# A change to a kernel

A Trainium2 kernel in raw Bass. Each change is traced through the code before it is run; then its result is given, and at the end why.

## The inputs

From the reference program:

~~~python
kernel_name = 'mk_xattn_ffn_d2_seqx_r2_c4c0eb'
~~~

The reference program's inputs, by name, type and shape:

~~~text
x: float32 [8, 512, 512]
ctx_768: float32 [8, 77, 384]
mask_1x1xSxS2_bk0: bool [1, 1, 512, 77]
mask_BxS2_bf1: bool [8, 77]
L0_xattn_ln_gamma: float32 [512]
L0_xattn_ln_beta: float32 [512]
L0_xattn_Wq: float32 [512, 1024]
L0_xattn_Wkv: float32 [384, 2048]
L0_xattn_Wo: float32 [1024, 512]
L0_xattn_bo: float32 [512]
L0_ffn_fast_b: float32 [16, 16]
L0_ffn_w_fc: float32 [2048, 512]
L0_ffn_w_proj: float32 [512, 2048]
L0_ffn_u: float32 [2048, 16]
L0_ffn_v: float32 [16, 512]
L0_ffn_gate: float32 []
L1_xattn_Wq: float32 [512, 512]
L1_xattn_Wk: float32 [384, 512]
L1_xattn_Wv: float32 [384, 512]
L1_xattn_Wo: float32 [512, 512]
L1_ffn_w1: float32 [2048, 512]
L1_ffn_conv_w: float32 [2048, 1, 3]
L1_ffn_conv_b: float32 [2048]
L1_ffn_w2: float32 [512, 2048]
~~~

## The kernel

This version passes the check below. Parts that the changes do not touch are left out, as marked.

~~~python
from contextlib import ExitStack
import concourse.bass as bass
from concourse import mybir
ALU = mybir.AluOpType
ACT = mybir.ActivationFunctionType
AX_X = mybir.AxisListType.X
F32 = mybir.dt.float32
F16 = mybir.dt.float16
BF16 = mybir.dt.bfloat16
U8 = mybir.dt.uint8
RMAX = bass.bass_isa.ReduceOp.max
RADD = bass.bass_isa.ReduceOp.add
P = 128
NSEQ, SEQ, DM = 8, 512, 512
NT = SEQ // P
KC = DM // P
NKEY, DCTX = 77, 384
CC = DCTX // P
NH = 16
# ... lines 20 to 31 left out
    def __init__(self, sem, name, lead, body, last, after=None):
        groups = sorted({g for _, g in lead + body + last})
        self.computed = after.computed if after else {g: sem(f"{name}_computed_{g}") for g in groups}
        self.evacuated = after.evacuated if after else {g: sem(f"{name}_evacuated_{g}") for g in groups}
# ... lines 36 to 40 left out
    def group(self, product):
        return next(g for x in ("body", "lead", "last") for n, g in self.lists[x] if n == product)
    def before(self, part, b, product):
        names = [n for n, _ in self.lists[part]]
        at = names.index(product)
        g = self.lists[part][at][1]
        k = sum(1 for _, x in self.lists[part][:at] if x == g)
        return self.base[g] + k if part == "lead" else self.start(b, g) + k
    def start(self, b, g):
        return self.base[g] + self.n_lead[g] + b * self.n_body[g]
    def wait_free(self, eng, part, b, product):
        n = self.before(part, b, product)
        if not (isinstance(n, int) and n == 0):
            eng.wait_ge(self.evacuated[self.group(product)], n)
    def wait_computed(self, eng, part, b, product):
        eng.wait_ge(self.computed[self.group(product)], self.before(part, b, product) + 1)
    def wait_evacuated(self, eng, part, b, product):
        eng.wait_ge(self.evacuated[self.group(product)], self.before(part, b, product) + 1)
# ... lines 59 to 76 left out
def program(nc, d, out):
    ctx = ExitStack()
    with ctx:
        def sem(name):
            return ctx.enter_context(nc.semaphore(name))
        W_BYTES, WORK_BYTES = 57344, 78080
        x_sb = ctx.enter_context(nc.sbuf_tensor("x_sb", [P, NSEQ * NT, DM], F32))
        w_mem = ctx.enter_context(nc.sbuf_tensor("w_mem", [P, W_BYTES // 2], F16))
        work_mem = ctx.enter_context(nc.sbuf_tensor("work_mem", [P, WORK_BYTES // 2], F16))
        ctxT = ctx.enter_context(nc.sbuf_tensor("ctxT", [P, 2, CC, NSEQ * NKEY], F16))
        id16 = ctx.enter_context(nc.sbuf_tensor("id16", [P, P], F16))
        idbf = ctx.enter_context(nc.sbuf_tensor("idbf", [P, P], BF16))
        id32 = ctx.enter_context(nc.sbuf_tensor("id32", [P, P], F32))
        ones = ctx.enter_context(nc.sbuf_tensor("ones", [P, P], F32))
        onebf = ctx.enter_context(nc.sbuf_tensor("onebf", [1, P], BF16))
        neghalf = ctx.enter_context(nc.sbuf_tensor("neghalf", [P, NT], F32))
        epsilon = ctx.enter_context(nc.sbuf_tensor("epsilon", [P, NT], F32))
        consts = ctx.enter_context(nc.sbuf_tensor("consts", [P, 96], F32))
        psum = ctx.enter_context(nc.psum_tensor("psum", [P, 8, 512], F32))
# ... lines 96 to 102 left out
        def bank16(i, n=1):
            return psum[:, i:i + n, :].rearrange("p b n -> p (b n)").bitcast(F16)\
                .rearrange("p (j n) -> p j n", n=P)
# ... lines 106 to 127 left out
        def prepare_attention(L, D, first):
            INNER = NH * D
            OC = INNER // P
            sp_w, sp_r = weights(), work()
            wq = sp_w.cut([2, KC, INNER], F16)
            wkv = sp_w.cut([2, CC, 2 * INNER], F16)
            wo = sp_w.cut([2, OC, DM], F16)
# ... lines 135 to 140 left out
            am, top, rec = (consts[:, base + 5 * i:base + 5 * i + 5] for i in range(3))
            qbias = consts[:, base + 15:base + 23]
            sc_exp, sc_out = consts[:, base + 23:base + 24], consts[:, base + 24:base + 25]
            name = f"prep_att{L}"
            got, scaled, tops, all_tops, recs, unit, hi, bias_mm, consts_done = (
# ... lines 146 to 149 left out
            def flat(ap):
# ... lines 151 to 235 left out
        norm_sems = [sem(f"norm_{n}") for n in ("stats", "meanvar", "rstd_step", "rstd", "xn", "xh", "xl")]
        norm_counts = {"sequences": 0, "steps": 0, "rstds": 0}
        class Norm:
# ... lines 239 to 255 left out
            def statistics(self, dve, b):
                c = b + self.seqs
                for t in range(NT):
                    dve.bn_stats(self.stats[:, t, :], x_sb[:, b * NT + t, :]).then_inc(self.stats_done, 1)
                dve.wait_ge(self.stats_done, c * NT + NT)
                dve.memset(self.holder, 0.0)
                for t in range(NT):
                    dve.bn_aggr(self.mv[:, t, :], self.stats[:, t, :]).then_inc(self.mv_done, 1)
            def rstds(self, pool, b):
                c, n = b + self.seqs, 0
                rstds = self.rstds0 + b * self.per_rstds
# ... lines 267 to 282 left out
                pool.wait_ge(self.rstd_done, rstds + 1)
# ... lines 284 to 286 left out
            def normalise(self, dve, b, t):
                earlier(dve, self.xl_done, b + self.seqs, NT, t, 2)
                self.wait_rstd(dve, b)
                dve.tensor_scalar(self.xn[:, t % 2, :], x_sb[:, b * NT + t, :], self.mv[:, t, 0:1],
                                  self.rstd[:, t:t + 1], ALU.subtract, ALU.mult).then_inc(self.xn_done, 1)
            def hi(self, act, b, t):
                act.wait_ge(self.xn_done, (b + self.seqs) * NT + t + 1)
                act.activation(self.xh[:, t, :], self.xn[:, t % 2, :], ACT.Copy).then_inc(self.xh_done, 1)
            def lo(self, dve, b, t):
                dve.wait_ge(self.xh_done, (b + self.seqs) * NT + t + 1)
                dve.tensor_tensor(self.xl[:, t, :], self.xn[:, t % 2, :], self.xh[:, t, :],
                                  ALU.subtract).then_inc(self.xl_done, 1)
            def pair(self, dve, b, t):
# ... lines 300 to 302 left out
                self.lo(dve, b, t + 1)
            def turn(self, pe, b, t, into):
                pe.wait_ge(self.xl_done, (b + self.seqs) * NT + t + 1)
                for half, src in enumerate((self.xh, self.xl)):
                    for k in range(KC):
                        last = pe.transpose(into[:, half * KC + k, :], src[:, t, k * P:(k + 1) * P], id16[:])
                return last
        att_sems = [sem(f"att_{n}") for n in ("k_hi", "v_hi", "q_hi", "max", "exp", "e_hi", "e_lo", "reciprocal",
                                              "o_hi", "o_lo", "bo_added")]
        att_plans = []
        def attention(L, D, w, lead_mask):
            INNER = NH * D
            OC = INNER // P
            HPG = P // D
            GPB = 4 // HPG
            NU = 2 * NT
            OW = D + 1
            s = work()
            norm = Norm(s, double=(L == 0))
            kbd = s.cut([2, OC, HPG, NKEY], F16)
            v = s.cut([2, NH, OW], F16)
            q = s.cut([2, OC, SEQ], F16)
            xT = s.cut([2 * KC, SEQ], F16)
            e = s.cut([8, NKEY], F32)
            eh, el = s.cut([8, NKEY], F16), s.cut([8, NKEY], F16)
            eT = s.cut([2, 8, P], F16)
            mx, rinv = s.cut([8], F32), s.cut([8], F32)
            o = s.cut([8, D], F32)
            oh, ol = s.cut([8, D], F16), s.cut([8, D], F16)
            oT = s.cut([2, OC, P], F16)
            khi, vhi, qhi, smax, sexp, split_hi, ssplit, rec, ohi, olo, bo_added = att_sems
# ... lines 334 to 365 stand in the diff
                        for wi, xi in first3:
# ... lines 367 to 376 stand in the diff
                        for wi, xi in first3:
                            for c in range(CC):
                                last = pe.matmul(psum[0:NKEY, 2 + i, :], ctxT[:, xi, c, bass.ds(b * NKEY, NKEY)],
                                                 wkv[:, wi, c, INNER + i * 512:INNER + (i + 1) * 512],
# ... lines 381 to 485 stand in the diff
                        last = act.activation(kbd[rows, 0, :, h, :].rearrange("p (a j) k -> p a j k", j=4),
# ... lines 487 to 537 stand in the diff
                            kbd[rows, 1, :, h, :].rearrange("p (a j) k -> p a j k", j=4),
# ... lines 539 to 566 stand in the diff
                            mv = mx.rearrange("p (a h) -> p a h", a=2)
                            dve.tensor_reduce(mv, sv, AX_X, ALU.max).then_inc(smax, 1)
                            dve.wait_ge(ssplit, (b + B0) * NU + n)
                            dve.wait_ge(smax, (b + B0) * NU + n + 1)
# ... lines 571 to 620 stand in the diff
                pass
            for en, f in zip(ENGINES, (nothing, gpsimd, scalar, vector, tensor)):
                parts[en].append(f)
        tail = work()
        tail.at = WORK_BYTES - 12544
        bo_nan, maskb = tail.cut([NT, DM], F32), tail.cut([NT, 4 * NKEY], BF16)
        def prepare_mask():
            s = tail
            m8 = s.cut([NT, NKEY], U8)
            mf = s.cut([NT, NKEY], F32)
            anyk, ranyk = s.cut([NT], F32), s.cut([NT], F32)
            mask_in, steps = sem("mask_in"), sem("mask_steps")
            def sync(sp):
                sp.dma_start(m8, d["mask0"].rearrange("(t p) k -> p t k", p=P)).then_inc(mask_in, 16)
            def vector(dve):
                n = [0]
                def step(ins):
# ... lines 638 to 643 left out
                step(dve.reciprocal(ranyk, anyk))
                step(dve.tensor_tensor(anyk, anyk, ranyk, ALU.mult))
                step(dve.tensor_scalar(anyk, anyk, 1.0, None, ALU.subtract))
                for t in range(NT - 1, -1, -1):
                    step(dve.tensor_scalar(bo_nan[:, t, :], bo_nan[:, 0, :], anyk[:, t:t + 1], None, ALU.add))
                step(dve.tensor_scalar(mf, mf, 1.0, -MASKED, ALU.subtract, ALU.mult))
# ... lines 650 to 654 left out
        def prepare_ffn0():
# ... lines 656 to 678 left out
            sums, scale, rscale = (small.cut([MH + KC], F32) for _ in range(3))
            bound, bsum = small.cut([MH], F32), small.cut([MH], F32)
            one = small.cut([16], F32)
            av, rav, gabs, bmax, btop, G, rG2, gav, g2 = (one[:, i:i + 1] for i in range(9))
            hid_scale = consts[:, 66:66 + MH]
            got, summed, steps, fc_ready, pj_ready, fc_turned, fc_stored, pj_turned, pj_stored, small_mm, v_top, \
                v_all, b_top, b_all, diag_done, bcast, d2_done, bcast2, u_mm, gate_abs = (sem(f"prep_ffn0_{n}") for n in (
# ... lines 686 to 689 left out
            def sync(sp):
                for dst, src in ((raw_fc, d["w_fc"].rearrange("(m p) n -> p m n", p=P)),
# ... lines 692 to 695 left out
                    sp.dma_start(dst, src).then_inc(got, 16)
# ... lines 697 to 838 left out
        def ffn0(w):
            s = work()
            norm = Norm(s, double=False)
            xT = s.cut([2 * KC, SEQ], F16)
# ... lines 843 to 856 left out
                def turn(part, b, seq):
                    for i, pr in enumerate(("xt01", "xt23")):
                        plan.wait_free(pe, part, b, pr)
                        for t in (2 * i, 2 * i + 1):
                            last = norm.turn(pe, seq, t, bank16(t % 2))
                        last.then_inc(plan.computed["x"], 1)
# ... lines 863 to 897 left out
                def store_x(part, b):
                    for i, pr in enumerate(("xt01", "xt23")):
                        plan.wait_computed(act, part, b, pr)
                        for t in (2 * i, 2 * i + 1):
                            last = act.activation(xT[:, :, t * P:(t + 1) * P], bank16(t % 2), ACT.Copy)
                        last.then_inc(plan.evacuated["x"], 1)
# ... lines 904 to 955 left out
                def body(part, b):
                    if part == "body":
                        norm.rstds(pool, b + 1)
                    for t in range(NT):
                        plan.wait_evacuated(pool, part, b, f"out{t}")
                        xt = x_sb[:, b * NT + t, :]
                        pool.tensor_tensor(xt, xt, tmp[:, t, :], ALU.add).then_inc(added, 1)
# ... lines 963 to 1035 left out
        def ffn1(w):
# ... lines 1037 to 1078 left out
                def turn_x(seq, t, ahead):
                    if t >= 2 or not isinstance(ahead, int) or ahead:
                        pe.wait_ge(misc_free, ahead + max(0, t - 1))
                    pe.wait_ge(xl_done, seq * NT + t + 1)
                    for half, src in enumerate((xh, xl)):
                        for k in range(KC):
                            last = pe.transpose(bank16(6 + t % 2)[:, half * KC + k, :], src[:, t, k * P:(k + 1) * P], id16[:])
                    last.then_inc(misc_done, 1)
# ... lines 1087 to 1142 left out
            def scalar(act):
                def round_up(seq):
                    act.wait_ge(sx_done, seq + 1)
                    for t in range(NT):
                        act.activation(xn[:, t, :], xn[:, t, :], ACT.Identity, bias=w["roundc"],
                                       scale=sx[:, t:t + 1]).then_inc(x_up, 1)
                def hi(seq, t):
                    act.wait_ge(xd_done, seq * NT + t + 1)
                    act.activation(xh[:, t, :], xn[:, t, :], ACT.Copy).then_inc(xh_done, 1)
                def store_x(use, t):
                    act.wait_ge(misc_done, use + 1)
                    act.activation(xT[:, :, t * P:(t + 1) * P], bank16(6 + t % 2), ACT.Copy).then_inc(misc_free, 1)
                def body(part, b):
                    for n in range(STEPS):
# ... lines 1157 to 1162 left out
                        if n < MH:
                            act.wait_ge(fc_done, b * MH + n + 1)
                            ring(act, silu, b, n, YC)
                            act.activation(yc[:, n % YC, :], psum[:, n % FB, :], ACT.Identity,
                                           bias=cb[:, n:n + 1], scale=cw[:, n, 1:2]).then_inc(conv1, 1)
                            if n in by_pool:
                                i = by_pool.index(n)
                                earlier(act, added, b, len(by_pool), i, LB)
                                act.activation(lb[:, i % LB, 0:SEQ - 1], psum[:, n % FB, 0:SEQ - 1], ACT.Copy,
                                               scale=cw[:, n, 0:1]).then_inc(left, 1)
# ... lines 1173 to 1194 left out
            def vector(dve):
# ... lines 1196 to 1255 left out
                def add_to_x(b, t0):
                    for t in (t0, t0 + 1):
                        dve.wait_ge(out_done, (b - 1) * NT + t + 1)
                        xt = x_sb[:, (b - 1) * NT + t, :]
# ... lines 1260 to 1263 left out
                def body(part, b):
                    for n in range(STEPS):
                        if 1 <= n <= MH:
# ... lines 1267 to 1269 left out
                            else:
                                dve.wait_ge(conv2, b * len(by_dve) + by_dve.index(m) + 1)
                            c = yc[:, m % YC, 0:SEQ - 1]
                            dve.scalar_tensor_tensor(out=c, in0=psum[:, m % FB, 1:SEQ], scalar=cw[:, m, 2:3],
                                                     in1=c, op0=ALU.mult, op1=ALU.add).then_inc(conv3, 1)
# ... lines 1275 to 1297 left out
                        if n in by_dve:
                            dve.wait_ge(conv1, b * MH + n + 1)
                            c = yc[:, n % YC, 1:SEQ]
                            dve.scalar_tensor_tensor(out=c, in0=psum[:, n % FB, 0:SEQ - 1], scalar=cw[:, n, 0:1],
                                                     in1=c, op0=ALU.mult, op1=ALU.add).then_inc(conv2, 1)
# ... lines 1303 to 1320 left out
            def gpsimd(pool):
                def lo(seq, t):
                    pool.wait_ge(xh_done, seq * NT + t + 1)
                    pool.tensor_tensor(xl[:, t, :], xn[:, t, :], xh[:, t, :], ALU.subtract).then_inc(xl_done, 1)
# ... lines 1325 to 1330 left out
                def body(part, b):
                    for n in range(STEPS):
                        if n in by_pool:
# ... lines 1334 to 1336 left out
                            pool.tensor_tensor(c, c, lb[:, i % LB, 0:SEQ - 1], ALU.add).then_inc(added, 1)
# ... lines 1338 to 1341 left out
                        if part != "last":
                            if n == STATS + 1:
                                norm.rstds(pool, b + 1)
                            if LO <= n < LO + NT:
                                lo(b + 1, n - LO)
                norm.rstds(pool, 0)
                for t in range(NT):
                    lo(0, t)
# ... lines 1350 to 1355 left out
            def sync(sp):
                for b in range(NSEQ):
                    sp.wait_ge(out_free, (b + 1) * NT)
                    sp.dma_start(out[b].rearrange("(t p) n -> p t n", p=P),
                                 x_sb[:, b * NT:(b + 1) * NT, :]).then_inc(stored, 16)
                sp.wait_ge(stored, 16 * NSEQ)
            for en, f in zip(ENGINES, (sync, gpsimd, scalar, vector, tensor)):
                parts[en].append(f)
        stored = sem("stored")
        meets = [0]
        met = sem("met")
        def meet():
            meets[0] += 1
            n = len(ENGINES) * meets[0]
            for e in ENGINES:
                def one(eng, n=n):
                    eng.drain().then_inc(met, 1)
                    eng.wait_ge(met, n)
# ... lines 1374 to 1401 stand in the diff
                                 x_sb[:, b * NT:(b + 1) * NT, :]).then_inc(stored, 16)
                sp.wait_ge(stored, 16 * NSEQ)
            parts["sync"].append(store)
        block = ctx.enter_context(nc.Block())
        @block.sync
        def _(sp):
            for f in parts["sync"]:
                f(sp)
        @block.gpsimd
        def _(pool):
            for f in parts["gpsimd"]:
                f(pool)
        @block.scalar
        def _(act):
            for f in parts["scalar"]:
                f(act)
        @block.vector
        def _(dve):
# ... lines 1420 to 1422 left out
        def _(pe):
# ... lines 1424 to 1456 left out
~~~

## The check

Each version is built for the chip and then run in the instruction-level simulator with its race detector on. The run must end, and the outputs must be finite and agree with the reference within bounds. A version can fail by a data race, a semaphore race, a deadlock, NaN or inf, wrong values, a read of memory that it has not written, or a refusal by the build. The simulator fills memory that was never written with NaN and refuses most reads of bytes that still belong to an earlier tile.

## Change 1, to the kernel above

~~~diff
--- before.py
+++ after.py
@@ -334,32 +334,45 @@
             cleared = sem(f"att{L}_cleared")
             B0 = 0 if L == 0 else NSEQ
             Q0 = 0 if L == 0 else NSEQ * att_plans[0][1]
-            xts = [("xt01", "g0"), ("xt23", "g1")]
-            head = [("k", "g0"), ("v", "g1")] + [(f"q{p}", "g2" if p % 2 == 0 else "g3") for p in range(OC // 2)]
-            rest = []
-            for n in range(NU + 4):
+            QP = OC // 2
+            SLOTS = NU + 5
+            q_group = ["g0", "g0", "g2", "g0"] if QP == 4 else ["g0", "g2"]
+            bank_of = {"g0": 0, "g2": 4}
+            q_slot = [9, 10, 11, 12] if QP == 4 else [9, 11]
+            x_slot = [3, 4, 5, 7]
+            x_tiles = [(f"xt{t}", "g4") for t in range(NT)]
+            head = [("k", "g0")] + [(f"q{p}", q_group[p]) for p in range(QP)]
+            def products(n, nxt):
+                x = []
                 if n < NU:
-                    rest.append((f"S{n}", "g0"))
+                    x.append((f"S{n}", "g0"))
+                if n == 0:
+                    x.append(("v", "g1"))
+                if nxt and n == NU:
+                    x.append(("k", "g0"))
+                if nxt and n in q_slot:
+                    x.append((f"q{q_slot.index(n)}", q_group[q_slot.index(n)]))
+                if n >= 6 and n % 2 == 0:
+                    x.append((f"WO{(n - 6) // 2}", "g4"))
+                if 2 <= n <= NU + 1:
+                    x.append((f"PV{n - 2}", "g2"))
+                if 4 <= n <= NU + 3:
+                    x.append((f"OT{n - 4}", "g3"))
+                if nxt and n in x_slot:
+                    x.append((f"xt{x_slot.index(n)}", "g4"))
                 if 1 <= n <= NU:
-                    rest.append((f"T{n - 1}", "g1"))
-                if n >= 5 and (n - 5) % 2 == 0:
-                    rest.append((f"WO{(n - 5) // 2}", "g4"))
-                if 2 <= n <= NU + 1:
-                    rest.append((f"PV{n - 2}", "g2"))
-                if 3 <= n <= NU + 2:
-                    rest.append((f"OT{n - 3}", "g3"))
-            plan = Plan(sem, "att", xts, head + xts + rest, head + rest, after=att_plans[0][0] if L else None)
-            att_plans.append((plan, OC // 2))
+                    x.append((f"T{n - 1}", "g1"))
+                return x
+            plan = Plan(sem, "att", x_tiles + head, [x for n in range(SLOTS) for x in products(n, True)],
+                        [x for n in range(SLOTS) for x in products(n, False)], after=att_plans[0][0] if L else None)
+            att_plans.append((plan, QP))
             wq, wkv, wo = w["wq"], w["wkv"], w["wo"]
             first3 = ((0, 0), (0, 1), (1, 0))
             def tensor(pe):
-                def turn(part, b, seq):
-                    for i, pr in enumerate(("xt01", "xt23")):
-                        plan.wait_free(pe, part, b, pr)
-                        for t in (2 * i, 2 * i + 1):
-                            last = norm.turn(pe, seq, t, bank16(2 * i + t % 2))
-                        last.then_inc(plan.computed[f"g{i}"], 1)
-                def body(part, b):
+                def turn_x(part, b, seq, t):
+                    plan.wait_free(pe, part, b, f"xt{t}")
+                    norm.turn(pe, seq, t, bank16(7)).then_inc(plan.computed["g4"], 1)
+                def keys(part, b, seq):
                     plan.wait_free(pe, part, b, "k")
                     for j in range(OC):
                         n = 0
@@ -367,10 +380,11 @@
                             for c in range(CC):
                                 last = pe.matmul(psum[:, j // 4, (j % 4) * NKEY:(j % 4 + 1) * NKEY],
                                                  wkv[:, wi, c, j * P:(j + 1) * P],
-                                                 ctxT[:, xi, c, bass.ds(b * NKEY, NKEY)],
+                                                 ctxT[:, xi, c, bass.ds(seq * NKEY, NKEY)],
                                                  start=(n == 0), stop=(n == 3 * CC - 1))
                                 n += 1
                     last.then_inc(plan.computed["g0"], 1)
+                def values_of_keys(part, b):
                     plan.wait_free(pe, part, b, "v")
                     for i in range(INNER // 512):
                         n = 0
@@ -381,105 +395,108 @@
                                                  start=(n == 0), stop=(n == 3 * CC - 1))
                                 n += 1
                     last.then_inc(plan.computed["g1"], 1)
-                    for g in ("g0", "g1"):
-                        pe.wait_ge(plan.evacuated[g], plan.start(b, g))
-                    for p in range(OC // 2):
-                        plan.wait_free(pe, part, b, f"q{p}")
-                        if p == 1:
-                            n = plan.start(b, "g4")
-                            if not isinstance(n, int) or n:
-                                pe.wait_ge(plan.evacuated["g4"], n)
-                        for i in range(2):
-                            j, n = 2 * p + i, 0
-                            for wi, xi in first3:
-                                for k in range(KC):
-                                    last = pe.matmul(psum[:, 4 + 2 * (p % 2) + i, :],
-                                                     wq[:, wi, k, j * P:(j + 1) * P], xT[:, xi * KC + k, :],
-                                                     start=(n == 0), stop=(n == 3 * KC - 1))
-                                    n += 1
-                        last.then_inc(plan.computed[plan.group(f"q{p}")], 1)
-                    if part == "body":
-                        turn(part, b, b + 1)
-                    def scores(u):
-                        t, hf = u // 2, u % 2
-                        if u == 0:
-                            for pr in ("k", "v", f"q{OC // 2 - 1}", f"q{OC // 2 - 2}"):
-                                plan.wait_evacuated(pe, part, b, pr)
-                        plan.wait_free(pe, part, b, f"S{u}")
-                        for bk in range(2):
-                            if L == 0:
-                                pe.matmul(psum[:, bk, 0:4 * NKEY], idbf[:], lead_mask[:, t, :],
-                                          start=True, stop=False)
-                            for gi in range(GPB):
-                                g = (2 * hf + bk) * GPB + gi
-                                for n, (ki, qi) in enumerate(first3):
-                                    last = pe.matmul(
-                                        psum[:, bk, gi * HPG * NKEY:(gi + 1) * HPG * NKEY],
-                                        q[:, qi, g, t * P:(t + 1) * P],
-                                        kbd[:, ki, g, :, :].rearrange("p h k -> p (h k)"),
-                                        start=(L == 1 and n == 0), stop=(L == 0 and gi == GPB - 1 and n == 2))
-                            if L == 1:
-                                last = pe.matmul(psum[:, bk, 0:4 * NKEY], onebf[:],
-                                                 lead_mask[:, bass.ds(b * 4 * NKEY, 4 * NKEY)],
-                                                 start=False, stop=True)
-                        last.then_inc(plan.computed["g0"], 1)
-                    def turn_e(u):
-                        plan.wait_free(pe, part, b, f"T{u}")
-                        pe.wait_ge(ssplit, (b + B0) * NU + u + 1)
-                        for i, src in enumerate((eh, el)):
-                            for h in range(8):
-                                last = pe.transpose(bank16(2 + i)[0:NKEY, h, :], src[:, h, :], id16[:])
-                        last.then_inc(plan.computed["g1"], 1)
-                    def values(u):
-                        plan.wait_free(pe, part, b, f"PV{u}")
-                        plan.wait_evacuated(pe, part, b, f"T{u}")
+                def queries(part, b, p):
+                    plan.wait_free(pe, part, b, f"q{p}")
+                    if p == 0:
+                        plan.wait_evacuated(pe, part, b, f"xt{NT - 1}")
+                    for i in range(2):
+                        j, n = 2 * p + i, 0
+                        for wi, xi in first3:
+                            for k in range(KC):
+                                last = pe.matmul(psum[:, bank_of[q_group[p]] + i, :],
+                                                 wq[:, wi, k, j * P:(j + 1) * P], xT[:, xi * KC + k, :],
+                                                 start=(n == 0), stop=(n == 3 * KC - 1))
+                                n += 1
+                    last.then_inc(plan.computed[q_group[p]], 1)
+                def scores(part, b, u):
+                    t, hf = u // 2, u % 2
+                    plan.wait_free(pe, part, b, f"S{u}")
+                    if u == 0:
+                        pe.wait_ge(plan.evacuated["g2"], plan.start(b, "g2"))
+                    for bk in range(2):
+                        if L == 0:
+                            pe.matmul(psum[:, bk, 0:4 * NKEY], idbf[:], lead_mask[:, t, :],
+                                      start=True, stop=False)
+                        for gi in range(GPB):
+                            g = (2 * hf + bk) * GPB + gi
+                            for n, (ki, qi) in enumerate(first3):
+                                last = pe.matmul(
+                                    psum[:, bk, gi * HPG * NKEY:(gi + 1) * HPG * NKEY],
+                                    q[:, qi, g, t * P:(t + 1) * P],
+                                    kbd[:, ki, g, :, :].rearrange("p h k -> p (h k)"),
+                                    start=(L == 1 and n == 0), stop=(L == 0 and gi == GPB - 1 and n == 2))
+                        if L == 1:
+                            last = pe.matmul(psum[:, bk, 0:4 * NKEY], onebf[:],
+                                             lead_mask[:, bass.ds(b * 4 * NKEY, 4 * NKEY)],
+                                             start=False, stop=True)
+                    last.then_inc(plan.computed["g0"], 1)
+                def turn_e(part, b, u):
+                    plan.wait_free(pe, part, b, f"T{u}")
+                    pe.wait_ge(ssplit, (b + B0) * NU + u + 1)
+                    for i, src in enumerate((eh, el)):
                         for h in range(8):
-                            hh = 8 * (u % 2) + h
-                            for n, (vi, ei) in enumerate(first3):
-                                last = pe.matmul(psum[:, 4 + h // 4, (h % 4) * OW:(h % 4 + 1) * OW],
-                                                 eT[0:NKEY, ei, h, :], v[0:NKEY, vi, hh, :],
-                                                 start=(n == 0), stop=(n == 2))
-                        last.then_inc(plan.computed["g2"], 1)
-                    def turn_o(u):
-                        plan.wait_free(pe, part, b, f"OT{u}")
-                        pe.wait_ge(olo, (b + B0) * NU + u + 1)
-                        for i, src in enumerate((oh, ol)):
-                            flat = src.rearrange("p h d -> p (h d)")
-                            for j in range(OC // 2):
-                                last = pe.transpose(bank16(6)[:, i * (OC // 2) + j, :], flat[:, j * P:(j + 1) * P],
-                                                    id16[:])
-                        last.then_inc(plan.computed["g3"], 1)
-                    def project(t):
-                        plan.wait_free(pe, part, b, f"WO{t}")
-                        plan.wait_evacuated(pe, part, b, f"OT{2 * t + 1}")
-                        n = 0
-                        for wi, oi in first3:
-                            for c in range(OC):
-                                last = pe.matmul(psum[:, 7, :], oT[:, oi, c, :], wo[:, wi, c, :],
-                                                 start=(n == 0), stop=(n == 3 * OC - 1))
-                                n += 1
-                        last.then_inc(plan.computed["g4"], 1)
-                    for n in range(NU + 4):
-                        if n < NU:
-                            scores(n)
-                        if 1 <= n <= NU:
-                            turn_e(n - 1)
-                        if n >= 5 and (n - 5) % 2 == 0:
-                            project((n - 5) // 2)
-                        if 2 <= n <= NU + 1:
-                            values(n - 2)
-                        if 3 <= n <= NU + 2:
-                            turn_o(n - 3)
-                turn("lead", 0, 0)
+                            last = pe.transpose(bank16(2 + i)[0:NKEY, h, :], src[:, h, :], id16[:])
+                    last.then_inc(plan.computed["g1"], 1)
+                def values(part, b, u):
+                    plan.wait_free(pe, part, b, f"PV{u}")
+                    plan.wait_evacuated(pe, part, b, f"T{u}")
+                    for h in range(8):
+                        hh = 8 * (u % 2) + h
+                        for n, (vi, ei) in enumerate(first3):
+                            last = pe.matmul(psum[:, 4 + h // 4, (h % 4) * OW:(h % 4 + 1) * OW],
+                                             eT[0:NKEY, ei, h, :], v[0:NKEY, vi, hh, :],
+                                             start=(n == 0), stop=(n == 2))
+                    last.then_inc(plan.computed["g2"], 1)
+                def turn_o(part, b, u):
+                    plan.wait_free(pe, part, b, f"OT{u}")
+                    pe.wait_ge(olo, (b + B0) * NU + u + 1)
+                    for i, src in enumerate((oh, ol)):
+                        flat = src.rearrange("p h d -> p (h d)")
+                        for j in range(QP):
+                            last = pe.transpose(bank16(6)[:, i * QP + j, :], flat[:, j * P:(j + 1) * P], id16[:])
+                    last.then_inc(plan.computed["g3"], 1)
+                def project(part, b, t):
+                    plan.wait_free(pe, part, b, f"WO{t}")
+                    plan.wait_evacuated(pe, part, b, f"OT{2 * t + 1}")
+                    n = 0
+                    for wi, oi in first3:
+                        for c in range(OC):
+                            last = pe.matmul(psum[:, 7, :], oT[:, oi, c, :], wo[:, wi, c, :],
+                                             start=(n == 0), stop=(n == 3 * OC - 1))
+                            n += 1
+                    last.then_inc(plan.computed["g4"], 1)
+                def body(part, b):
+                    for slot in range(SLOTS):
+                        for name, _ in products(slot, part == "body"):
+                            if name[0] == "S":
+                                scores(part, b, int(name[1:]))
+                            elif name == "v":
+                                values_of_keys(part, b)
+                            elif name == "k":
+                                keys(part, b, b + 1)
+                            elif name[0] == "q":
+                                queries(part, b, int(name[1:]))
+                            elif name[:2] == "WO":
+                                project(part, b, int(name[2:]))
+                            elif name[:2] == "PV":
+                                values(part, b, int(name[2:]))
+                            elif name[:2] == "OT":
+                                turn_o(part, b, int(name[2:]))
+                            elif name[:2] == "xt":
+                                turn_x(part, b, b + 1, int(name[2:]))
+                            else:
+                                turn_e(part, b, int(name[1:]))
+                for t in range(NT):
+                    turn_x("lead", 0, 0, t)
+                keys("lead", 0, 0)
+                for p in range(QP):
+                    queries("lead", 0, p)
                 each_sequence(pe, body)
             def scalar(act):
-                def store_x(part, b):
-                    for i, pr in enumerate(("xt01", "xt23")):
-                        plan.wait_computed(act, part, b, pr)
-                        for t in (2 * i, 2 * i + 1):
-                            last = act.activation(xT[:, :, t * P:(t + 1) * P], bank16(2 * i + t % 2), ACT.Copy)
-                        last.then_inc(plan.evacuated[f"g{i}"], 1)
-                def body(part, b):
+                def store_x(part, b, t):
+                    plan.wait_computed(act, part, b, f"xt{t}")
+                    act.activation(xT[:, :, t * P:(t + 1) * P], bank16(7), ACT.Copy).then_inc(plan.evacuated["g4"], 1)
+                def k_hi(part, b):
                     plan.wait_computed(act, part, b, "k")
                     for h in range(HPG):
                         rows = slice(h * D, (h + 1) * D)
@@ -487,51 +504,63 @@
                                               psum[rows, 0:OC // 4, 0:4 * NKEY].rearrange("p a (j k) -> p a j k", j=4),
                                               ACT.Copy)
                     last.then_inc(khi, 1)
-                    plan.wait_computed(act, part, b, "v")
-                    act.activation(v[0:NKEY, 0, :, 0:D],
-                                   psum[0:NKEY, 2:2 + INNER // 512, :].rearrange("p a (h x) -> p (a h) x", x=D),
-                                   ACT.Copy).then_inc(vhi, 1)
-                    for p in range(OC // 2):
-                        plan.wait_computed(act, part, b, f"q{p}")
-                        for i in range(2):
-                            j = 2 * p + i
-                            last = act.activation(q[:, 0, j, :], psum[:, 4 + 2 * (p % 2) + i, :], ACT.Identity,
-                                                  bias=w["qbias"][:, j:j + 1])
-                        last.then_inc(qhi, 1)
-                        if part == "body":
-                            for t in range(p * 2 * NT // OC, (p + 1) * 2 * NT // OC):
-                                norm.hi(act, b + 1, t)
-                    if part == "body":
-                        store_x(part, b)
-                    for n in range(NU + 2):
-                        if n < NU:
-                            plan.wait_evacuated(act, part, b, f"S{n}")
-                            act.activation(e, e, ACT.Exp, scale=w["sc_exp"]).then_inc(sexp, 1)
-                            act.wait_ge(sexp, (b + B0) * NU + n + 1)
-                            act.wait_ge(plan.computed["g1"], plan.before(part, b, f"T{n}"))
-                            act.activation(eh, e, ACT.Copy).then_inc(split_hi, 1)
-                        if 1 <= n <= NU:
-                            u = n - 1
+                def q_hi(part, b, p):
+                    plan.wait_computed(act, part, b, f"q{p}")
+                    for i in range(2):
+                        j = 2 * p + i
+                        last = act.activation(q[:, 0, j, :], psum[:, bank_of[q_group[p]] + i, :], ACT.Identity,
+                                              bias=w["qbias"][:, j:j + 1])
+                    last.then_inc(qhi, 1)
+                def body(part, b):
+                    for n in range(SLOTS):
+                        if part == "body" and n - 1 in x_slot:
+                            store_x(part, b, x_slot.index(n - 1))
+                        if 2 <= n <= NU + 1:
+                            u = n - 2
                             plan.wait_computed(act, part, b, f"T{u}")
                             act.wait_ge(plan.computed["g2"], plan.before(part, b, f"PV{u}"))
                             act.activation(eT[0:NKEY, :, :, :].rearrange("p a h n -> p (a h) n"),
                                            bank16(2, 2)[0:NKEY], ACT.Copy).then_inc(plan.evacuated["g1"], 1)
-                        if 2 <= n <= NU + 1:
-                            u = n - 2
+                        if n < NU:
+                            plan.wait_evacuated(act, part, b, f"S{n}")
+                            act.activation(e, e, ACT.Exp, scale=w["sc_exp"]).then_inc(sexp, 1)
+                        if n == 0:
+                            plan.wait_computed(act, part, b, "v")
+                            act.activation(v[0:NKEY, 0, :, 0:D],
+                                           psum[0:NKEY, 2:2 + INNER // 512, :].rearrange("p a (h x) -> p (a h) x",
+                                                                                         x=D),
+                                           ACT.Copy).then_inc(vhi, 1)
+                        if n < NU:
+                            act.wait_ge(sexp, (b + B0) * NU + n + 1)
+                            act.wait_ge(plan.computed["g1"], plan.before(part, b, f"T{n}"))
+                            act.activation(eh, e, ACT.Copy).then_inc(split_hi, 1)
+                        if 3 <= n <= NU + 2:
+                            u = n - 3
                             plan.wait_evacuated(act, part, b, f"PV{u}")
                             act.wait_ge(plan.computed["g3"], plan.before(part, b, f"OT{u}"))
                             act.activation(oh, o, ACT.Copy).then_inc(ohi, 1)
+                        if part == "body":
+                            if 1 <= n <= NT:
+                                norm.hi(act, b + 1, n - 1)
+                            if n == NU:
+                                k_hi(part, b)
+                            if n in q_slot:
+                                q_hi(part, b, q_slot.index(n))
                 for t in range(NT):
                     norm.hi(act, 0, t)
-                store_x("lead", 0)
+                for t in range(NT):
+                    store_x("lead", 0, t)
+                k_hi("lead", 0)
+                for p in range(QP):
+                    q_hi("lead", 0, p)
                 each_sequence(act, body)
             def vector(dve):
                 dve.memset(kbd.rearrange("p a j h k -> p (a j h k)"), 0.0)
                 dve.memset(v[:, 0].rearrange("p h x -> p (h x)"), 1.0)
                 dve.memset(v[:, 1].rearrange("p h x -> p (h x)"), 0.0).then_inc(cleared, 1)
-                def body(part, b):
+                def k_lo(part, b, seq):
                     plan.wait_computed(dve, part, b, "k")
-                    dve.wait_ge(khi, b + B0 + 1)
+                    dve.wait_ge(khi, seq + B0 + 1)
                     for h in range(HPG):
                         rows = slice(h * D, (h + 1) * D)
                         last = dve.tensor_tensor(
@@ -539,28 +568,42 @@
                             psum[rows, 0:OC // 4, 0:4 * NKEY].rearrange("p a (j k) -> p a j k", j=4),
                             kbd[rows, 0, :, h, :].rearrange("p (a j) k -> p a j k", j=4), ALU.subtract)
                     last.then_inc(plan.evacuated["g0"], 1)
-                    plan.wait_computed(dve, part, b, "v")
-                    dve.wait_ge(vhi, b + B0 + 1)
-                    dve.tensor_tensor(v[0:NKEY, 1, :, 0:D],
-                                      psum[0:NKEY, 2:2 + INNER // 512, :].rearrange("p a (h x) -> p (a h) x", x=D),
-                                      v[0:NKEY, 0, :, 0:D], ALU.subtract).then_inc(plan.evacuated["g1"], 1)
-                    if part == "body":
-                        norm.statistics(dve, b + 1)
-                    for p in range(OC // 2):
-                        dve.wait_ge(qhi, Q0 + b * (OC // 2) + p + 1)
-                        for i in range(2):
-                            j = 2 * p + i
-                            last = dve.scalar_tensor_tensor(
-                                out=q[:, 1, j, :], in0=psum[:, 4 + 2 * (p % 2) + i, :],
-                                scalar=w["qbias"][:, j:j + 1], in1=q[:, 0, j, :], op0=ALU.add, op1=ALU.subtract)
-                        last.then_inc(plan.evacuated[plan.group(f"q{p}")], 1)
-                        if part == "body":
-                            ts = range(p * 2 * NT // OC, (p + 1) * 2 * NT // OC)
-                            for t in ts:
-                                norm.normalise(dve, b + 1, t)
-                            for t in ts:
-                                norm.lo(dve, b + 1, t)
-                    for n in range(NU + 4):
+                def q_lo(seq, p):
+                    dve.wait_ge(qhi, Q0 + seq * QP + p + 1)
+                    for i in range(2):
+                        j = 2 * p + i
+                        last = dve.scalar_tensor_tensor(
+                            out=q[:, 1, j, :], in0=psum[:, bank_of[q_group[p]] + i, :],
+                            scalar=w["qbias"][:, j:j + 1], in1=q[:, 0, j, :], op0=ALU.add, op1=ALU.subtract)
+                    last.then_inc(plan.evacuated[q_group[p]], 1)
+                def body(part, b):
+                    ov = psum[:, 4:6, 0:4 * OW].rearrange("p a (h x) -> p a h x", x=OW)
+                    rv = rinv.rearrange("p (a h) -> p a h", a=2)
+                    for n in range(SLOTS + 1):
+                        if n >= 7 and n % 2 == 1:
+                            t = (n - 7) // 2
+                            plan.wait_computed(dve, part, b, f"WO{t}")
+                            if L == 0:
+                                dve.wait_ge(bo_added, b * NT + t + 1)
+                            xt = x_sb[:, b * NT + t, :]
+                            dve.scalar_tensor_tensor(out=xt, in0=psum[:, 7, :], scalar=w["sc_out"], in1=xt,
+                                                     op0=ALU.mult, op1=ALU.add).then_inc(plan.evacuated["g4"], 1)
+                        if 5 <= n <= NU + 4:
+                            u = n - 5
+                            c0 = (u % 2) * QP
+                            plan.wait_computed(dve, part, b, f"OT{u}")
+                            dve.tensor_copy(oT[:, :, c0:c0 + QP, :],
+                                            bank16(6)[:, 0:OC, :].rearrange("p (i j) n -> p i j n", i=2))\
+                                .then_inc(plan.evacuated["g3"], 1)
+                        if 3 <= n <= NU + 2:
+                            u = n - 3
+                            plan.wait_computed(dve, part, b, f"PV{u}")
+                            dve.reciprocal(rv, ov[:, :, :, D]).then_inc(rec, 1)
+                            dve.wait_ge(rec, (b + B0) * NU + u + 1)
+                            dve.wait_ge(ohi, (b + B0) * NU + u)
+                            dve.tensor_tensor(o.rearrange("p (a h) x -> p a h x", a=2), ov[:, :, :, 0:D],
+                                              rv.unsqueeze(3).to_broadcast([P, 2, 4, D]),
+                                              ALU.mult).then_inc(plan.evacuated["g2"], 1)
                         if n < NU:
                             plan.wait_computed(dve, part, b, f"S{n}")
                             sv = psum[:, 0:2, 0:4 * NKEY].rearrange("p a (h k) -> p a h k", h=4)
@@ -571,50 +614,46 @@
                             dve.tensor_tensor(e.rearrange("p (a h) k -> p a h k", a=2), sv,
                                               mv.unsqueeze(3).to_broadcast([P, 2, 4, NKEY]),
                                               ALU.subtract).then_inc(plan.evacuated["g0"], 1)
-                        if n >= 5 and (n - 5) % 2 == 0:
-                            t = (n - 5) // 2
-                            plan.wait_computed(dve, part, b, f"WO{t}")
-                            if L == 0:
-                                dve.wait_ge(bo_added, b * NT + t + 1)
-                            xt = x_sb[:, b * NT + t, :]
-                            dve.scalar_tensor_tensor(out=xt, in0=psum[:, 7, :], scalar=w["sc_out"], in1=xt,
-                                                     op0=ALU.mult, op1=ALU.add).then_inc(plan.evacuated["g4"], 1)
-                        if 2 <= n <= NU + 1:
-                            u = n - 2
-                            plan.wait_computed(dve, part, b, f"PV{u}")
-                            ov = psum[:, 4:6, 0:4 * OW].rearrange("p a (h x) -> p a h x", x=OW)
-                            rv = rinv.rearrange("p (a h) -> p a h", a=2)
-                            dve.reciprocal(rv, ov[:, :, :, D]).then_inc(rec, 1)
-                            dve.wait_ge(rec, (b + B0) * NU + u + 1)
-                            dve.wait_ge(ohi, (b + B0) * NU + u)
-                            dve.tensor_tensor(o.rearrange("p (a h) x -> p a h x", a=2), ov[:, :, :, 0:D],
-                                              rv.unsqueeze(3).to_broadcast([P, 2, 4, D]),
-                                              ALU.mult).then_inc(plan.evacuated["g2"], 1)
+                        if n == 0:
+                            plan.wait_computed(dve, part, b, "v")
+                            dve.wait_ge(vhi, b + B0 + 1)
+                            dve.tensor_tensor(v[0:NKEY, 1, :, 0:D],
+                                              psum[0:NKEY, 2:2 + INNER // 512, :].rearrange("p a (h x) -> p (a h) x",
+                                                                                            x=D),
+                                              v[0:NKEY, 0, :, 0:D], ALU.subtract).then_inc(plan.evacuated["g1"], 1)
+                        if 3 <= n <= NU + 2:
+                            u = n - 3
                             dve.wait_ge(ohi, (b + B0) * NU + u + 1)
                             dve.tensor_tensor(ol, o, oh, ALU.subtract).then_inc(olo, 1)
-                        if 3 <= n <= NU + 2:
-                            u = n - 3
-                            c0 = (u % 2) * (OC // 2)
-                            plan.wait_computed(dve, part, b, f"OT{u}")
-                            dve.tensor_copy(oT[:, :, c0:c0 + OC // 2, :],
-                                            bank16(6)[:, 0:OC, :].rearrange("p (i j) n -> p i j n", i=2))\
-                                .then_inc(plan.evacuated["g3"], 1)
+                        if part == "body":
+                            if n == 0:
+                                norm.statistics(dve, b + 1)
+                            if 1 <= n <= NT:
+                                norm.normalise(dve, b + 1, n - 1)
+                            if 2 <= n <= NT + 1:
+                                norm.lo(dve, b + 1, n - 2)
+                            if n == NU:
+                                k_lo(part, b, b + 1)
+                            if n in q_slot:
+                                q_lo(b + 1, q_slot.index(n))
                 norm.statistics(dve, 0)
                 norm.pair(dve, 0, 0)
                 norm.pair(dve, 0, 2)
+                k_lo("lead", 0, 0)
+                for p in range(QP):
+                    q_lo(0, p)
                 each_sequence(dve, body)
             def gpsimd(pool):
                 def body(part, b):
-                    if L == 0:
-                        pool.wait_ge(norm.xn_done, (b + 1) * NT)
-                        for t in range(NT):
-                            xt = x_sb[:, b * NT + t, :]
-                            pool.tensor_tensor(xt, xt, bo_nan[:, t, :], ALU.add).then_inc(bo_added, 1)
-                    if part == "body":
-                        norm.rstds(pool, b + 1)
                     for u in range(NU):
                         pool.wait_ge(split_hi, (b + B0) * NU + u + 1)
                         pool.tensor_tensor(el, e, eh, ALU.subtract).then_inc(ssplit, 1)
+                        if u == 0 and part == "body":
+                            norm.rstds(pool, b + 1)
+                        if L == 0 and 1 <= u <= NT:
+                            pool.wait_ge(norm.xn_done, (b + 1) * NT)
+                            xt = x_sb[:, b * NT + u - 1, :]
+                            pool.tensor_tensor(xt, xt, bo_nan[:, u - 1, :], ALU.add).then_inc(bo_added, 1)
                 norm.rstds(pool, 0)
                 each_sequence(pool, body)
             def nothing(sp):
@@ -1374,28 +1413,31 @@
                 parts[e].append(one)
         phase_start()
         meet()
-        w0 = prepare_attention(0, 64, True)
-        prepare_mask()
-        meet()
-        attention(0, 64, w0, maskb)
-        meet()
-        if d["stop"] != 1:
+        if d["stop"] < 5:
+            w0 = prepare_attention(0, 64, True)
+            prepare_mask()
+            meet()
+            attention(0, 64, w0, maskb)
+            meet()
+        if d["stop"] not in (1, 5, 6):
             w1 = prepare_ffn0()
             meet()
             ffn0(w1)
             meet()
-        if d["stop"] not in (1, 2):
+        if d["stop"] not in (1, 2, 5, 7):
+            if d["stop"] == 6:
+                attention_alone()
             w2 = prepare_attention(1, 32, False)
             row = prepare_mask1()
             meet()
             attention(1, 32, w2, row)
             meet()
-        if d["stop"] not in (1, 2, 3):
+        if d["stop"] not in (1, 2, 3, 6, 7):
             w3 = prepare_ffn1()
             meet()
             ffn1(w3)
             meet()
-        if d["stop"] in (1, 2, 3):
+        if d["stop"] in (1, 2, 3, 6, 7):
             def store(sp):
                 for b in range(NSEQ):
                     sp.dma_start(out[b].rearrange("(t p) n -> p t n", p=P),
~~~

### Trace

1. Hunks in order.
 - Plan lists: `xts`/`head`/`rest` give way to `products(n, nxt)` over `SLOTS = NU + 5`. The lead now holds x tiles, k and q. The x tiles move to g4; q moves to g0 and g2.
 - `tensor`: next-sequence k, q and xt now run inside the current body. q uses banks 0-1 or 4-5; xt uses bank 7.
 - `scalar`, `vector`: evacuations move to new slots (`k_hi`, `q_hi`, `k_lo`, `q_lo`).
 - `gpsimd`: `rstds` and `bo_nan` adds move into the u loop.
 - Top level: new `stop` codes. No `cut` changes, so no space sum is needed.

2. Sizes. Layer 0: D=64, OC=8, HPG=2, GPB=2, NU=8, QP=4, SLOTS=13. Layer 1: OC=4, QP=2. Per body, g0 holds S0-S7 (slots 0-7), k (8), q0 (9), q1 (10), q3 (12). g1 holds v (0), T0-T7 (1-8). g2 holds PV0-PV7 (2-9), q2 (11). g3 holds OT0-OT7 (4-11). g4 holds xt0 (3), xt1 (4), xt2 (5), WO0 (6), xt3 (7), WO1 (8), WO2 (10), WO3 (12). In layer 1, q0 is at slot 9 on g0 and q1 at 11 on g2. The PE walks `products` itself, so computed order equals plan order.

3. Does evacuation follow the same order in each group? g0 is all DVE: S at n=0..7, `k_lo` at 8, `q_lo` at 9, 10, 12. g2: PV u at n=u+3, PV7 at 10, q2 at 11. g3: OT u at n=u+5. g1 mixes DVE (v) and ACT (T), and g4 mixes ACT (xt, iterations 4, 5, 6, 8) and DVE (WO, 7, 9, 11, 13). In each mixed group `plan.wait_free` holds the next product until the earlier evacuation, so the increments are ordered. No semaphore race here. `range(SLOTS + 1)` reaches n=13, which evacuates WO3.

4. Counts. Layer 0 lead gives g0 = 4 (k, q0, q1, q3), g2 = 1, g4 = 4. Body adds g0 12, g1 9, g2 9, g3 8, g4 8. S0 of b=0 waits evacuated g0 >= 4, and `pe.wait_ge(plan.evacuated["g2"], plan.start(b, "g2"))` waits 1: every q and k. For b=1 the values are 16 and 10. Last uses `start(7, g)`, which counts seven bodies. The formula for `base` after layer 0 is left out; it serves generic lists in the printed methods. `Q0` = 8*4 = 32 equals layer 0's `qhi` increments. `khi` uses `seq + B0 + 1`, once per sequence.

5. Lead deadlock? PE: xt0-xt3 each wait the previous evacuation. ACT does four `norm.hi`, then `store_x`; DVE's two `pair` calls supply xn and xl. k computes, ACT `k_hi`, DVE `k_lo`, then q0 waits g0 >= 1 and xt3's evacuation at 4. q1 needs q0, q3 needs q1. DVE and ACT both go p=0..3. It drains.

6. Does `cleared`, never waited in the changed code, leave `k_hi` racing the memset of `kbd`? ACT's `norm.hi(act, 0, t)` waits `xn_done`, incremented by a DVE instruction after the memsets. The Trainium skill calls VectorE strict FIFO and says the next op does not start until the pipe empties, so the memsets precede it. `k_hi` follows on ACT.

7. Middle trip, slot n. PE S_n needs S_{n-1} evacuated, by DVE n-1. PV_{n-2} needs T_{n-2} evacuated (ACT n, T_{n-2} computed in slot n-1) and PV_{n-3} evacuated (DVE n, before its S). OT_{n-4} needs `olo` from DVE n-1. T_{n-1} needs `ssplit` from the eh of ACT n-1. ACT n's eh waits T_{n-1}, the end of slot n; nothing earlier in slot n needs that eh. DVE n's `ol` needs ACT n's `oh`, which needs PV_{n-3} evacuated earlier in DVE n and OT_{n-4} in... the wait is `before(OT{n-3})`, so OT_{n-4} in slot n, reached without `ol` of n. No cycle.

8. xt and norm: slot 3's xt0 needs lo0 (DVE n=2), which needs hi0 (ACT n=1) and normalise 0 (DVE n=1). xt1 in slot 4 needs xt0 stored at the start of ACT 4; ACT 3 ends on hi2 from DVE 3's normalise, which follows `ol` of DVE 3. xn parity: normalise 2 at n=3 waits lo0 at n=2; normalise 3 at n=4 waits lo1 at n=3. WO0 in slot 6 needs xt2 (ACT 6 start) and OT1 (DVE 6 start). xt3 in slot 7 needs WO0 evacuated at DVE 7 start. WO1 needs xt3 (ACT 8) and OT3 (DVE 8). All reachable.

9. Tail: k at slot 8 needs S7 evacuated (DVE 7). q0 at 9 needs `k_lo` at DVE 8's end, needing `k_hi` at ACT 8's end; ACT 8 needs only slot-8 OT4 and earlier items. q1 at 10 needs DVE 9. q2 at 11 needs PV7 evacuated at DVE 10. q3 at 12 needs q1 from DVE 10. WO3 needs OT7, DVE 12. Closed.

10. Buffers overwritten too early? `kbd` and `q` for b+1 are written after k or q computes, later on the PE than S7; the Trainium skill states matmuls complete in program order. `xT` is written at ACT 4 after xt0, which follows the previous body's q3. `v` hi is written after v computes, later than PV7; v lo waits `vhi`, and T0 waits v's evacuation, so PV0 sees both. `xh`/`xl` of b+1 come after ACT 8 stored xt3.

11. `oT`: OT2's copy at DVE 7 rewrites half 0 that WO0 reads. At n=7 DVE first does `plan.wait_computed(dve, part, b, f"WO{t}")` with t=0. OT4 at 9 and OT6 at 11 follow WO1 and WO2; the next body's OT0 follows n=13. `e`: DVE waits `ssplit`. `o`: DVE waits `ohi`, and its wait on `rec`, after the earlier `ol`, covers that read. `el` is overwritten after split_hi, which waited the previous T.

12. PSUM collisions: banks 4-5 switch from PV to q only after PV7 evacuates, and back through `wait_free`. Bank 7 alternates through g4. Two readers of k, v or q banks are ordered by `khi`, `vhi`, `qhi`. Eight fp16 transposes of 128 columns fill 2 KiB, one bank.

13. Pool: `rstds` after u=0 needs statistics at DVE 0's end, needing v from ACT 0; ACT 0 does not need pool. DVE 1's S1 needs ssplit for u=0, issued before. `bo_nan` adds at u=1..4 wait `xn_done >= (b+1)*NT`, met by the previous body; WO waits `bo_added`. Statistics of b+1 touch other tiles.

14. Top level: `d["stop"] < 5` needs an integer; its value is in left-out lines. `attention_alone` is reached only for 6. A full run below 5 (not 1-3) goes through all four phases.

15. Forecast: no fault found. The riskiest new access is q2 written to banks 4-5 beside PV, closed by `plan.wait_free(pe, part, b, f"q{p}")` on g2. What remains is the unseen `base` total and the `stop` value. The version should pass.

Verdict before the run: it passes the check (chance of passing: 80 in 100).

### Result

The version passed the check.

## Why change 1 passed

A near version deadlocked:

~~~text
DeadlockException: Deadlock detected!
simulate(): machine quiescent with 8 timeline(s) still parked — deadlock:
  Core 0: ACT waits for PE, PE waits for ACT.
  The program has branches, so an instruction said to be still to come may never run.
  Core 0: ACT is stuck at I-813 (Activation, kernel.py:533): att_computed_g1 (Sem136) is 4 and must be >= 5. PE I-5129 (Matmult, kernel.py:392) adds 1 on each pass of its loop, and PE is stuck in that loop at I-5372; 35 more instructions would add to it.
[cut]
~~~

From that version to this one:

~~~diff
--- before.py
+++ after.py
@@ -340,5 +340,6 @@
             bank_of = {"g0": 0, "g2": 4}
             q_slot = [9, 10, 11, 12] if QP == 4 else [9, 11]
-            x_tiles = [(f"xt{t}", "g3") for t in range(NT)]
+            x_slot = [3, 4, 5, 7]
+            x_tiles = [(f"xt{t}", "g4") for t in range(NT)]
             head = [("k", "g0")] + [(f"q{p}", q_group[p]) for p in range(QP)]
             def products(n, nxt):
@@ -358,6 +359,6 @@
                 if 4 <= n <= NU + 3:
                     x.append((f"OT{n - 4}", "g3"))
-                if nxt and 3 <= n < 3 + NT:
-                    x.append((f"xt{n - 3}", "g3"))
+                if nxt and n in x_slot:
+                    x.append((f"xt{x_slot.index(n)}", "g4"))
                 if 1 <= n <= NU:
                     x.append((f"T{n - 1}", "g1"))
@@ -371,5 +372,5 @@
                 def turn_x(part, b, seq, t):
                     plan.wait_free(pe, part, b, f"xt{t}")
-                    norm.turn(pe, seq, t, bank16(6)).then_inc(plan.computed["g3"], 1)
+                    norm.turn(pe, seq, t, bank16(7)).then_inc(plan.computed["g4"], 1)
                 def keys(part, b, seq):
                     plan.wait_free(pe, part, b, "k")
@@ -495,5 +496,5 @@
                 def store_x(part, b, t):
                     plan.wait_computed(act, part, b, f"xt{t}")
-                    act.activation(xT[:, :, t * P:(t + 1) * P], bank16(6), ACT.Copy).then_inc(plan.evacuated["g3"], 1)
+                    act.activation(xT[:, :, t * P:(t + 1) * P], bank16(7), ACT.Copy).then_inc(plan.evacuated["g4"], 1)
                 def k_hi(part, b):
                     plan.wait_computed(act, part, b, "k")
@@ -513,4 +514,6 @@
                 def body(part, b):
                     for n in range(SLOTS):
+                        if part == "body" and n - 1 in x_slot:
+                            store_x(part, b, x_slot.index(n - 1))
                         if 2 <= n <= NU + 1:
                             u = n - 2
@@ -540,6 +543,4 @@
                             if 1 <= n <= NT:
                                 norm.hi(act, b + 1, n - 1)
-                            if 3 <= n < 3 + NT:
-                                store_x(part, b, n - 3)
                             if n == NU:
                                 k_hi(part, b)
~~~

The riskiest place is slot 4, where `products` issues OT0, then xt1, then T3. ACT's `eh` copy at n=4 waits for `plan.before(part, b, f"T{n}")`, which is 1 (v) + 4 (T0 to T3) = 5.

In the near version xt1 shared g3 and bank 6 with OT0, so its `wait_free` needed OT0 evacuated. DVE does that at n=5, after its n=4 `ol`, which waits for `ohi` from ACT's n=4 `oh`, behind the stuck `eh`. The cycle is thus ACT to PE to DVE to ACT.

The message fits: `att_computed_g1` is 4 and must reach 5, so v and T0 to T2 are done and T3 is missing. PE's own wait is not printed, so xt1 as its stopping point is likely. "PE waits for ACT" fits too, since near `store_x` also incremented `plan.evacuated["g3"]`.

Here xt uses g4 and bank 7. In slot 4 the `wait_free` of xt1 needs only xt0 evacuated, by `if part == "body" and n - 1 in x_slot:` at the top of ACT's n=4, before `eh`. `x_slot = [3, 4, 5, 7]` skips slot 6, where WO0 would put xt3 behind a DVE n=7 evacuation. That placement is not run.

Given in-order queues with blocking waits, the cycle follows from the code; the message shows the block.

On a chip. No chip run of this version is shown, and a pass in the simulator leaves that open.

The trace in hindsight. The forecast was right. Step 8 decided it: "xt1 in slot 4 needs xt0 stored at the start of ACT 4", and WO0 evacuated before xt3 in slot 7. Both recount correctly.

Step 10 is false where it says "`xh`/`xl` of b+1 come after ACT 8 stored xt3". `norm.hi(act, b + 1, n - 1)` writes `xh` at n=1 to 4 of body b, and lo follows at DVE n=2 to 5. What protects them is xt3's store at ACT n=8 of the previous body, or in the lead for b=0.

Step 6 leans on the Trainium skill's pipe flush, which the skill says is not a data-visibility fence; what carries the close is that ACT waits for `xn_done`, incremented by a DVE instruction after the memsets on a strict FIFO queue. Steps 4, 8 (`earlier`) and 14 rest on left-out lines. The simulator pass settles `base` and `stop` for this run.

To carry over. When a product is moved into an interleaved slot, list which engine and iteration frees its bank, and check that nothing on that engine up to that evacuation waits, directly or through another engine, for a product issued later in the same slot.
